# A change to a kernel

A Trainium2 kernel in raw Bass. Each change is traced through the code before it is run; then its result is given, and at the end why.

## The inputs

From the reference program:

~~~python
kernel_name = 'mk_perceiver_d1_seqx_r4_9c0083'
~~~

The reference program's inputs, by name, type and shape:

~~~text
x: float32 [2, 256, 256]
ctx_1024: float32 [2, 4096, 256]
L0_xattn_w_q: float32 [256, 1024]
L0_xattn_w_k: float32 [256, 1024]
L0_xattn_w_v: float32 [256, 1024]
L0_xattn_w_o: float32 [1024, 256]
L0_attn_Wq: float32 [256, 1024]
L0_attn_Wkv: float32 [256, 2048]
L0_attn_Wo: float32 [1024, 256]
L0_attn_pre_proj: float32 [16, 16]
L0_attn_post_proj: float32 [16, 16]
L0_attn_mem_k: float32 [16, 16, 64]
L0_attn_mem_v: float32 [16, 16, 64]
L0_ffn_w_gate: float32 [768, 256]
L0_ffn_w_up: float32 [768, 256]
L0_ffn_w_down: float32 [256, 768]
~~~

## The kernel

This version passes the check below. Parts that the changes do not touch are left out, as marked.

~~~python
from contextlib import ExitStack
import concourse.bass as bass
from concourse import mybir
F32 = mybir.dt.float32
F32R = mybir.dt.float32r
ALU = mybir.AluOpType
ACT = mybir.ActivationFunctionType
X = mybir.AxisListType.X
P = 128
BATCH, SEQ, D = 2, 256, 256
CTX = 4096
HEADS, DH = 16, 64
INNER = HEADS * DH
TOK_TILES = BATCH * SEQ // P
QT = SEQ // P
DC = D // P
PAIRS = HEADS // 2
SCALE = DH ** -0.5
# ... lines 19 to 26 left out
    def sem(self, name):
        return self.stack.enter_context(self.nc.semaphore(name))
def wait_past(eng, sem, value):
    if not isinstance(value, int) or value > 0:
        eng.wait_ge(sem, value)
NORMALISED = 3 * TOK_TILES
def normalise_rows(dve, x, out, stats, moments, chain, inverse_std):
    n = 0
    for t in range(TOK_TILES):
        dve.bn_stats(stats[:, t, :], x[:, t, :]).then_inc(chain, 1)
    n += TOK_TILES
    dve.wait_ge(chain, n)
    for t in range(TOK_TILES):
        dve.bn_aggr(moments[:, t, :], stats[:, t, :]).then_inc(chain, 1)
    n += TOK_TILES
    dve.wait_ge(inverse_std, 3)
    for t in range(TOK_TILES):
        dve.tensor_scalar(out[:, t, :], x[:, t, :], moments[:, t, 0:1], moments[:, t, 1:2],
                          ALU.subtract, ALU.mult).then_inc(chain, 1)
    assert n + TOK_TILES == NORMALISED
def invert_std(pool, moments, power, chain, inverse_std):
    pool.memset(power[:, :], -0.5).then_inc(inverse_std, 1)
    pool.wait_ge(chain, 2 * TOK_TILES)
    pool.tensor_scalar(moments[:, :, 1], moments[:, :, 1], EPS, None, ALU.add).then_inc(inverse_std, 1)
    pool.wait_ge(inverse_std, 2)
    pool.tensor_tensor(moments[:, :, 1], moments[:, :, 1], power[:, :], ALU.pow).then_inc(inverse_std, 1)
def cross_attention(nc, x, ctx_in, w_q, w_k, w_v, w_o, x_res, ident):
    CHUNK = 512
    STEPS = CTX // CHUNK
# ... lines 56 to 63 stand in the diff
        ctx_rows = r.sbuf("ctx_rows", [P, 2, LOAD, D])
        ctxT_hi = r.sbuf("ctxT_hi", [P, DC, CTX], F32R)
        ctxT_lo = r.sbuf("ctxT_lo", [P, DC, CTX], F32R)
        k_split = r.sbuf("k_split", [P, 2, CTX], F32R)
        k_ones = r.sbuf("k_ones", [P, 2, CTX], F32R)
        v_rows = r.sbuf("v_rows", [P, CTX // P, 2 * DH])
# ... lines 70 to 75 stand in the diff
        xnT = r.sbuf("xnT", [P, DC, BATCH * SEQ])
        stats = r.sbuf("stats", [P, TOK_TILES, 6])
        moments = r.sbuf("moments", [P, TOK_TILES, 2])
        power = r.sbuf("power", [P, TOK_TILES])
        w_raw = r.sbuf("w_raw", [P, 3, DC, 2 * DH])
        w_hi = r.sbuf("w_hi", [P, 2, DC, 2 * DH], F32R)
        w_lo = r.sbuf("w_lo", [P, 2, DC, 2 * DH], F32R)
        wq_pair = r.sbuf("wq_pair", [P, DC, 2 * DH])
        wo_pair = r.sbuf("wo_pair", [P, D])
        step_max = r.sbuf("step_max", [P, QT, 2, STEPS])
        row_max = r.sbuf("row_max", [P, QT, 2])
        neg_max = r.sbuf("neg_max", [P, QT, P])
        recip = r.sbuf("recip", [P, SEQ])
        outT = r.sbuf("outT", [P, SEQ])
        ones = r.sbuf("ones", [P, DH])
        scores = [r.psum("scores_a", [P, 2, CHUNK]), r.psum("scores_b", [P, 2, CHUNK])]
        k_ps = [r.psum("k_ps0", [P, CHUNK]), r.psum("k_ps1", [P, CHUNK])]
        v_ps = r.psum("v_ps", [P, CHUNK])
# ... lines 94 to 102 stand in the diff
        xT_made = r.sem("xT_made")
        xT_copied = r.sem("xT_copied")
        ctxT_made = r.sem("ctxT_made")
        ctx_high = r.sem("ctx_high")
        ctx_low = r.sem("ctx_low")
        w_high = r.sem("w_high")
        w_low = r.sem("w_low")
        wq_copied = r.sem("wq_copied")
        q_made = r.sem("q_made")
        q_high = r.sem("q_high")
        q_low = r.sem("q_low")
        k_made = r.sem("k_made")
        k_high = r.sem("k_high")
        k_low = r.sem("k_low")
        k_copied = r.sem("k_copied")
        vT_made = r.sem("vT_made")
        vT_copied = r.sem("vT_copied")
        v_made = r.sem("v_made")
        v_copied = r.sem("v_copied")
        pre_made = r.sem("pre_made")
        max_done = r.sem("max_done")
        max_chain = r.sem("max_chain")
        maxT_made = r.sem("maxT_made")
        max_ready = r.sem("max_ready")
        scores_made = r.sem("scores_made")
        exp_done = r.sem("exp_done")
        sum_done = r.sem("sum_done")
        fold_done = r.sem("fold_done")
        pv_done = r.sem("pv_done")
        den_made = r.sem("den_made")
        recip_done = r.sem("recip_done")
        outT_ready = r.sem("outT_ready")
        y_made = r.sem("y_made")
        y_added = r.sem("y_added")
        def vT_bank(j):
# ... lines 138 to 164 stand in the diff
            return b - 1 if is_first(i) else b
        x_tiles = x.rearrange("b (t p) d -> p (b t) d", p=P)
        ctx_tiles = ctx_in.rearrange("b (p t) d -> b p t d", p=P)
# ... lines 168 to 188 stand in the diff
        @block.gpsimd
# ... lines 190 to 209 stand in the diff
            def copy_v(it, j):
                act.wait_ge(v_made, STEPS * it + j + 1)
# ... lines 212 to 221 stand in the diff
                        act.activation(q_twice[half:half + DH, h, :], v_ps[h * DH:(h + 1) * DH, 0:SEQ],
                                       ACT.Copy).then_inc(q_high, 1)
                for j in range(STEPS + 1):
                    if j < STEPS:
                        keys = slice(j * CHUNK, (j + 1) * CHUNK)
                        act.wait_ge(k_made, STEPS * it + j + 1)
                        ps = k_ps[j % 2]
                        act.activation(k_split[0:DH, A, keys], ps[0:DH, :], ACT.Copy).then_inc(k_high, 1)
                        act.activation(k_split[DH:P, B, keys], ps[DH:P, :], ACT.Copy).then_inc(k_high, 1)
                    if j > 0:
                        keys = slice((j - 1) * CHUNK, j * CHUNK)
                        act.wait_ge(k_high, 2 * (STEPS * it + j))
                        act.activation(k_ones[0:DH, A, keys], k_split[0:DH, A, keys].bitcast(F32), ACT.Copy
                                       ).then_inc(k_copied, 1)
                        act.activation(k_ones[DH:P, B, keys], k_split[DH:P, B, keys].bitcast(F32), ACT.Copy
                                       ).then_inc(k_copied, 1)
                    if j > 2:
                        copy_vT(it, j - 3)
                    if j > 3:
                        copy_v(it, j - 4)
                copy_vT(it, STEPS - 2)
                copy_v(it, STEPS - 3)
                act.wait_ge(maxT_made, it + 1)
                act.activation(q_low_max[DH:P, A, :], k_ps[0][DH:P, 0:SEQ], ACT.Copy).then_inc(max_ready, 1)
                copy_v(it, STEPS - 2)
                copy_vT(it, STEPS - 1)
                for j in range(STEPS):
                    for h in (A, B):
                        n = 2 * (STEPS * it + j) + h
                        act.wait_ge(scores_made, n + 1)
                        if j >= 2 or not is_first(it):
                            act.wait_ge(sum_done, n - 3)
                            act.wait_ge(pv_done, STEPS * it + j - 1)
                        act.activation(probs[:, j % 2, h, :], flat_scores[h], ACT.Exp, scale=SCALE
                                       ).then_inc(exp_done, 1)
                    if j == 0:
                        copy_v(it, STEPS - 1)
                    if next_group(b, i, j) is not None:
                        context_high(act, next_group(b, i, j))
                if next_group(b, i, STEPS) is not None:
# ... lines 262 to 270 stand in the diff
            dve.wait_ge(x_loaded, 16)
            normalise_rows(dve, x_res, xn, stats, moments, norm_chain, inverse_std)
            def divide(before):
                dve.wait_ge(den_made, before + 1)
                dve.reciprocal(recip[:, :], out_ps[:, 0:SEQ]).then_inc(recip_done, 1)
                dve.wait_ge(recip_done, before + 1)
                wait_past(dve, y_made, before)
                dve.tensor_tensor(outT[:, :], out_ps[:, SEQ:2 * SEQ], recip[:, :], ALU.mult).then_inc(outT_ready, 1)
            def add_output(before, b):
                dve.wait_ge(y_made, before + 1)
                dst = x_res[:, b * QT:(b + 1) * QT, :]
                dve.tensor_tensor(dst, dst, out_ps[:, :].rearrange("p (t d) -> p t d", t=QT), ALU.add
                                  ).then_inc(y_added, 1)
            def body(it, b, i):
                def low_queries():
                    dve.wait_ge(q_high, 4 * it + 4)
                    dve.tensor_tensor(q_low_max[0:DH, A, :], v_ps[0:DH, 0:SEQ], q_twice[0:DH, A, :].bitcast(F32),
                                      ALU.subtract).then_inc(q_low, 1)
                    dve.tensor_tensor(q_low_max[DH:P, B, :], v_ps[DH:P, 0:SEQ], q_twice[DH:P, B, :].bitcast(F32),
                                      ALU.subtract).then_inc(q_low, 1)
                if not is_first(it):
                    divide(it - 1)
                for j in range(STEPS + 1):
                    if j < STEPS:
                        keys = slice(j * CHUNK, (j + 1) * CHUNK)
                        n = STEPS * it + j
                        ps = k_ps[j % 2]
                        dve.wait_ge(k_high, 2 * n + 1)
                        dve.tensor_tensor(k_split[DH:P, A, keys], ps[0:DH, :], k_split[0:DH, A, keys].bitcast(F32),
                                          ALU.subtract).then_inc(k_low, 1)
                        dve.wait_ge(k_high, 2 * n + 2)
                        dve.tensor_tensor(k_split[0:DH, B, keys], ps[DH:P, :], k_split[DH:P, B, keys].bitcast(F32),
                                          ALU.subtract).then_inc(k_low, 1)
                    if j == 1 and not is_first(it):
                        add_output(it - 1, last_batch(b, i))
                    if j > 0:
                        for h in (A, B):
                            dve.wait_ge(pre_made, 2 * (STEPS * it + j - 1) + h + 1)
                            dve.tensor_reduce(step_max[:, :, 1 - h, j - 1], scores[h][:, :, :], X, ALU.max
                                              ).then_inc(max_done, 1)
                    if j == 2:
                        low_queries()
                dve.wait_ge(max_done, 2 * STEPS * (it + 1))
                dve.tensor_reduce(row_max[:, :, :], step_max[:, :, :, :], X, ALU.max).then_inc(max_chain, 1)
                dve.wait_ge(max_chain, 2 * it + 1)
                dve.tensor_scalar(neg_max[:, :, 0:P:DH], row_max[:, :, :], -1.0, None, ALU.mult
                                  ).then_inc(max_chain, 1)
                dve.wait_ge(maxT_made, it + 1)
                dve.tensor_copy(q_low_max[0:DH, B, :], k_ps[0][0:DH, 0:SEQ]).then_inc(max_ready, 1)
                for j in range(STEPS):
                    for h in (A, B):
                        n = 2 * (STEPS * it + j) + h
                        dve.wait_ge(exp_done, n + 1)
                        if j == 0:
                            dve.tensor_copy(prob_sum[:, h, :], probs[:, 0, h, :]).then_inc(sum_done, 1)
                        else:
                            dve.wait_ge(sum_done, n - 1)
                            dve.tensor_tensor(prob_sum[:, h, :], prob_sum[:, h, :], probs[:, j % 2, h, :], ALU.add
                                              ).then_inc(sum_done, 1)
                    if next_group(b, i, j) is not None:
                        context_low(dve, next_group(b, i, j))
                dve.wait_ge(sum_done, 2 * STEPS * (it + 1))
                half = KT * SEQ // 2
                dve.tensor_tensor(prob_sum[:, :, 0:half], prob_sum[:, :, 0:half], prob_sum[:, :, half:2 * half],
                                  ALU.add).then_inc(fold_done, 1)
                dve.wait_ge(fold_done, 2 * it + 1)
                dve.tensor_tensor(prob_sum[:, :, 0:SEQ], prob_sum[:, :, 0:SEQ], prob_sum[:, :, SEQ:2 * SEQ],
                                  ALU.add).then_inc(fold_done, 1)
# ... lines 339 to 345 stand in the diff
                            dve.wait_ge(xT_made, c + 1)
                            dve.tensor_copy(xnT[:, c, :], k_ps[c][:, :]).then_inc(xT_copied, 1)
                pairs_of_batch(dve, b, body)
            divide(BATCH * PAIRS - 1)
            add_output(BATCH * PAIRS - 1, BATCH - 1)
        @block.tensor
# ... lines 352 to 371 stand in the diff
                for c in range(DC):
                    for t in range(TOK_TILES):
                        last = pe.transpose(k_ps[c][:, t * P:(t + 1) * P], xn[:, t, c * P:(c + 1) * P], ident[:, :])
                    last.then_inc(xT_made, 1)
            def project_q(it, b):
                pe.wait_ge(wq_copied, it + 1)
                for c in range(DC):
                    last = mm(v_ps[:, 0:SEQ], wq_pair[:, c, :], xnT[:, c, b * SEQ:(b + 1) * SEQ],
                              start=(c == 0), stop=(c == DC - 1))
                last.then_inc(q_made, 1)
            def project(out, kind, keys):
                passes = [(w, s, c) for w, s in ((w_hi, ctxT_lo), (w_lo, ctxT_hi), (w_hi, ctxT_hi)) for c in range(DC)]
                for n, (w, s, c) in enumerate(passes):
                    last = mm(out, w[:, kind, c, :], s[:, c, keys], start=(n == 0), stop=(n == len(passes) - 1))
                return last
            def project_k(it, j):
                project(k_ps[j % 2][:, :], 0, slice(j * CHUNK, (j + 1) * CHUNK)).then_inc(k_made, 1)
            def project_vT(it, j):
                if j == 0:
                    wait_past(pe, y_added, it)
                elif vT_bank(j) is vT_bank(j - 1):
                    pe.wait_ge(vT_copied, STEPS * it + j)
                else:
                    pe.wait_ge(vT_copied, STEPS * it + j - 1)
                project(vT_bank(j)[:, :], 1, slice(j * CHUNK, (j + 1) * CHUNK)).then_inc(vT_made, 1)
            def transpose_v(it, j):
                pe.wait_ge(vT_copied, STEPS * it + j + 1)
# ... lines 399 to 402 left out
                for t in range(KT):
                    last = pe.transpose(v_bank(j)[:, t * P:(t + 1) * P], vT_sb[j % 2][:, t * P:(t + 1) * P], ident[:, :])
                last.then_inc(v_made, 1)
            def scores_for_max(it, j):
                keys = slice(j * CHUNK, (j + 1) * CHUNK)
                for h in (A, B):
# ... lines 409 to 413 left out
                    for qt in range(QT):
                        last = mm(scores[h][:, qt, :], q_twice[:, h, qt * P:(qt + 1) * P], k_split[:, h, keys],
                                  start=True, stop=True)
                    last.then_inc(pre_made, 1)
            def scores_by_keys(it, j, h):
                if j > 0:
                    pe.wait_ge(exp_done, 2 * (STEPS * it + j - 1) + h + 1)
                for t in range(KT):
                    keys = slice((j * KT + t) * P, (j * KT + t + 1) * P)
                    out = flat_scores[h][:, t * SEQ:(t + 1) * SEQ]
                    mm(out, k_split[:, h, keys], q_twice[:, h, :], start=True, stop=False)
                    last = mm(out, k_ones[:, h, keys], q_low_max[:, h, :], start=False, stop=True)
                last.then_inc(scores_made, 1)
            def product_with_v(it, j):
                if j == 0:
                    pe.wait_ge(v_copied, STEPS * (it + 1))
                pe.wait_ge(exp_done, 2 * (STEPS * it + j) + 2)
                for t in range(KT):
                    for h in (A, B):
                        last = mm(out_ps[h * DH:(h + 1) * DH, SEQ:2 * SEQ],
                                  v_rows[:, j * KT + t, h * DH:(h + 1) * DH],
                                  probs[:, j % 2, h, t * SEQ:(t + 1) * SEQ],
                                  start=(j == 0 and t == 0), stop=(j == STEPS - 1 and t == KT - 1))
                last.then_inc(pv_done, 1)
            def sum_over_keys(it):
                pe.wait_ge(fold_done, 2 * it + 2)
                for h in (A, B):
                    last = mm(out_ps[h * DH:(h + 1) * DH, 0:SEQ], ones[:, :], prob_sum[:, h, 0:SEQ],
                              start=True, stop=True)
                last.then_inc(den_made, 1)
            def project_output(it):
                pe.wait_ge(outT_ready, it + 1)
                pe.wait_ge(wo_loaded, 16 * (it + 1))
                for qt in range(QT):
                    last = mm(out_ps[:, qt * D:(qt + 1) * D], outT[:, qt * P:(qt + 1) * P], wo_pair[:, :],
                              start=True, stop=True)
                last.then_inc(y_made, 1)
            def body(it, b, i):
                project_q(it, b)
                if not is_first(it):
                    sum_over_keys(it - 1)
                pe.wait_ge(w_low, it + 1)
# ... lines 456 to 464 stand in the diff
                        project_vT(it, j - 3)
                    if j > 3:
                        transpose_v(it, j - 4)
                scores_for_max(it, STEPS - 2)
                project_vT(it, STEPS - 3)
                transpose_v(it, STEPS - 4)
                scores_for_max(it, STEPS - 1)
                project_vT(it, STEPS - 2)
                transpose_v(it, STEPS - 3)
                project_vT(it, STEPS - 1)
                pe.wait_ge(max_chain, 2 * it + 2)
                for qt in range(QT):
                    last = pe.transpose(k_ps[0][:, qt * P:(qt + 1) * P], neg_max[:, qt, :], ident[:, :])
                last.then_inc(maxT_made, 1)
                transpose_v(it, STEPS - 2)
                pe.wait_ge(q_low, 2 * it + 2)
                pe.wait_ge(max_ready, 2 * it + 2)
                pe.wait_ge(k_copied, 2 * STEPS * (it + 1))
                for j in range(STEPS):
                    for h in (A, B):
                        scores_by_keys(it, j, h)
                    if j == 0:
                        transpose_v(it, STEPS - 1)
                    if j > 0:
                        product_with_v(it, j - 1)
                    if next_group(b, i, j) is not None:
                        transpose_context(next_group(b, i, j))
                product_with_v(it, STEPS - 1)
# ... lines 493 to 506 stand in the diff
MEM = 16
KEYS = MEM + SEQ
ROWS = P // HEADS
GPS = 2
STEP_ROWS = GPS * ROWS
SA_STEPS = SEQ // STEP_ROWS
RING = 3
LOW = -3.0e38
FF = 768
FC = FF // P
BLOCK = 32
NB = FF * D // P // BLOCK
W_MAX = 2.0 ** 3 - 1.0
ROUND = 1.5 * 2.0 ** 23
TINY = 1e-12
WT_BANKS = FF * D // P // 512
GATE, UP, DOWN = range(3)
W_OPS = 9
W_PARTS = 6
def load_ffn_weight(sp, dst, w, loaded):
    sp.dma_start(dst.rearrange("p (t i) -> p t i", t=w.shape[0] // P),
                 w.rearrange("(t p) i -> p t i", p=P)).then_inc(loaded, 16)
def quantise_weight(dve, part, w, scales, chain, done):
    blocks = [P, NB, BLOCK]
    w = w.rearrange("p (b k) -> p b k", k=BLOCK)
    top, bottom, scale, inverse = (scales[:, n, :] for n in range(4))
# ... lines 533 to 543 left out
    elif part == 3:
        dve.wait_ge(chain, done + 5)
        dve.tensor_tensor(w, w, inverse.unsqueeze(2).to_broadcast(blocks), ALU.mult).then_inc(chain, 1)
# ... lines 547 to 551 left out
    else:
        dve.wait_ge(chain, done + 8)
        dve.tensor_tensor(w, w, scale.unsqueeze(2).to_broadcast(blocks), ALU.mult).then_inc(chain, 1)
def transpose_weight(pe, w, row_tiles, k, out, ident):
    width = FF * D // P // row_tiles
    c, t = k // row_tiles, k % row_tiles
    return pe.transpose(out, w[:, t * width + c * P:t * width + (c + 1) * P], ident[:, :])
def self_attention(nc, w_q, w_kv, w_o, pre_proj, post_proj, mem_k, mem_v, w_gate, w_up, hidden_wT,
                   x_res, ident):
    with ExitStack() as stack:
        r = Resources(nc, stack)
        shared = r.sbuf("shared", [P, 3 * HEADS * P])
        wq_sb = shared[:, 0:DC * INNER].rearrange("p (c n) -> p c n", c=DC)
        wkv_sb = shared[:, DC * INNER:3 * DC * INNER].rearrange("p (c n) -> p c n", c=DC)
# ... lines 566 to 574 left out
        xnT = normed[:, TOK_TILES * D:].rearrange("p (c n) -> p c n", c=DC)
# ... lines 576 to 582 left out
        memk_sb = r.sbuf("memk_sb", [P, 2, DH])
        memv_sb = r.sbuf("memv_sb", [MEM, HEADS, DH])
# ... lines 585 to 601 left out
        bank = [r.psum(f"bank{n}", [P, 2, 512]) for n in range(4)]
# ... lines 603 to 611 left out
        inverse_std = r.sem("inverse_std2")
# ... lines 613 to 645 left out
        def projection_bank(n):
            return bank[n % 4 if n < NQK else 2 + n % 2][:, 0, :]
        def hidden_bank(n):
            return bank[2 + n // 2 % 2][:, n % 2, :]
# ... lines 650 to 655 left out
        def _(sp):
            sp.dma_start(wq_sb, w_q.rearrange("(c p) n -> p c n", p=P)).then_inc(wq_in, 16)
            sp.dma_start(wkv_sb, w_kv.rearrange("(c p) n -> p c n", p=P)).then_inc(wkv_in, 16)
            sp.dma_start(proj_sb[:, 0, :], pre_proj).then_inc(small_in, 16)
            sp.dma_start(proj_sb[:, 1, :], post_proj).then_inc(small_in, 16)
            sp.dma_start(memv_sb[:, :, :], mem_v.rearrange("h m d -> m h d")).then_inc(small_in, 16)
            for pair in range(PAIRS):
                sp.dma_start(memk_sb[pair * MEM:(pair + 1) * MEM, :, :],
                             mem_k[2 * pair:2 * pair + 2].rearrange("h m d -> m h d")).then_inc(small_in, 16)
            for n, w in ((GATE, w_gate), (UP, w_up)):
                load_ffn_weight(sp, hidden_w[n], w, hidden_in)
            sp.dma_start(wo_sb[:, :, :], w_o.rearrange("(c p) n -> p c n", p=P)).then_inc(wo_in, 16)
            for b in range(BATCH):
                for t in range(QT):
                    if b > 0:
                        sp.wait_ge(mix_made, (b - 1) * SA_STEPS + (t + 1) * SA_STEPS // QT)
                    for h in range(HEADS):
                        n = (b * QT + t) * PAIRS + h // 2
                        sp.wait_ge(dots_copied[n % 2], n // 2 + 1)
                        keys = dot_keys(t)
                        sp.dma_start(grouped[h * ROWS:(h + 1) * ROWS, t, :, 0:keys],
                                     dots_sb[:, h, 0:keys]).then_inc(regrouped[h // 2], 16)
        @block.gpsimd
        def _(pool):
# ... lines 680 to 689 left out
            invert_std(pool, moments, power, norm_chain, inverse_std)
            pool.wait_ge(inverse_std, 3)
            pool.memset(q_padded[DH:P, 0:HEADS:2, :], 0.0).then_inc(zeroed, 1)
            pool.wait_ge(zeroed, 1)
            pool.memset(q_padded[0:DH, 1:HEADS:2, :], 0.0).then_inc(zeroed, 1)
            pool.wait_ge(zeroed, 2)
            for n in range(BATCH * SA_STEPS):
                s = n % SA_STEPS
                keys = step_keys(s)
                if n >= RING:
                    pool.wait_ge(post_made, n - RING + 1)
                if s < RING:
                    pool.memset(expd[:, n % RING, :, keys:KEYS], 0.0).then_inc(tail_zero, 1)
# ... lines 703 to 706 left out
        def copy_projection(copy, n):
            kind, m = projections[n]
            src = projection_bank(n)
            if kind == Q:
                queries = src.rearrange("p (t g r) -> p t g r", g=P // ROWS, r=ROWS)
                for half in range(2):
                    rows = slice(half * DH, (half + 1) * DH)
# ... lines 714 to 720 left out
        def copy_dots(eng, scaled_copy, n):
            t = n // PAIRS % QT
            pair = n % PAIRS
            keys = dot_keys(t)
# ... lines 725 to 727 left out
            scaled_copy(dots_sb[:, 2 * pair:2 * pair + 2, 0:keys], bank[n % 2][:, :, 0:keys]
# ... lines 729 to 732 left out
        def mixed_source(n, rows, half, at):
            return bank[0][0:rows, half, at:at + GPS * P].rearrange("p (g k r) -> p g k r", g=GPS, k=HEADS)
        @block.scalar
        def _(act):
            def copy(out, src):
                return act.activation(out, src, ACT.Copy)
            def scaled_copy(out, src):
                return act.activation(out, src, ACT.Copy, scale=SCALE)
# ... lines 741 to 744 left out
            def exponentials(n):
                keys = step_keys(n % SA_STEPS)
# ... lines 747 to 750 left out
                for g in range(GPS):
                    act.activation(expd[:, n % RING, g, 0:keys], bank[1 + n % RING][:, g, 0:keys], ACT.Exp,
# ... lines 753 to 768 left out
            for b in range(BATCH):
# ... lines 770 to 779 left out
                for n in range(b * PAIRS, (b + 1) * PAIRS):
                    act.wait_ge(out_made, n + 1)
                    copy(outT[:, n % PAIRS, :], bank[2 + n % 2][:, 0, 0:SEQ]).then_inc(out_copied, 1)
        @block.vector
        def _(dve):
            normalise_rows(dve, x_res, xn, stats, moments, norm_chain, inverse_std)
            for c in range(DC):
                dve.wait_ge(xT_made, c + 1)
                dve.tensor_copy(xnT[:, c, :], bank[0][:, c, :]).then_inc(xT_copied, 1)
            dve.tensor_reduce(same_row[:, :], ident[:, :].rearrange("p (h r) -> p r h", r=ROWS), X, ALU.add
                              ).then_inc(kron_chain, 1)
            dve.wait_ge(kron_made, 1)
            dve.tensor_copy(rep[:, :, :].rearrange("p a k -> p (a k)"), bank[3][:, 0, 0:2 * HEADS]
                            ).then_inc(kron_chain, 1)
            dve.wait_ge(memk_made, 1)
            for b in range(BATCH):
                dve.tensor_copy(kT[:, :, b, 0:MEM], bank[3][:, 1, 0:P].rearrange("p (k m) -> p k m", m=MEM)
                                ).then_inc(memk_copied, 1)
            dve.wait_ge(kron_chain, 2)
            for n in range(2):
                dve.tensor_tensor(kron[:, n, :, :], rep[:, n, :].unsqueeze(2).to_broadcast([P, HEADS, ROWS]),
                                  same_row[:, :].unsqueeze(1).to_broadcast([P, HEADS, ROWS]), ALU.mult
# ... lines 802 to 821 left out
            def maximum(n):
                keys = step_keys(n % SA_STEPS)
                ps = bank[1 + n % RING]
                dve.wait_ge(mix_made, n + 1)
                last = ps[:, :, keys - STEP_ROWS:keys]
                dve.tensor_tensor(last, last, causal[:, :, :], ALU.add).then_inc(masked, 1)
                dve.wait_ge(masked, n + 1)
                dve.tensor_reduce(top[:, n % RING, :], ps[:, :, 0:keys], X, ALU.max).then_inc(top_done, 1)
# ... lines 830 to 851 left out
            for b in range(BATCH):
# ... lines 853 to 865 left out
                for n in range(b * QT, (b + 1) * QT):
                    dve.wait_ge(y_made, n + 1)
                    dve.tensor_tensor(x_res[:, n, :], x_res[:, n, :], bank[2 + n % 2][:, 1, 0:D], ALU.add
                                      ).then_inc(y_added, 1)
        @block.tensor
        def _(pe):
            mm = pe.matmul
            pe.wait_ge(norm_chain, NORMALISED)
            for c in range(DC):
                for t in range(TOK_TILES):
                    last = pe.transpose(bank[0][:, c, t * P:(t + 1) * P], xn[:, t, c * P:(c + 1) * P], ident[:, :])
                last.then_inc(xT_made, 1)
            pe.wait_ge(xT_copied, DC)
            pe.wait_ge(wq_in, 16)
            def small_constants():
                pe.wait_ge(small_in, 16 * (3 + PAIRS))
                pe.wait_ge(consts, 3 + GPS * STEP_ROWS)
                mm(bank[3][:, 0, 0:2 * HEADS], spread[:, :], proj_sb[:, :, :].rearrange("p a k -> p (a k)"),
                   start=True, stop=True).then_inc(kron_made, 1)
                pe.transpose(bank[3][:, 1, 0:P], memk_sb[:, :, :].rearrange("p a d -> p (a d)"), ident[:, :]
                             ).then_inc(memk_made, 1)
            def project(n):
# ... lines 888 to 896 left out
                for c in range(DC):
# ... lines 898 to 901 left out
                    else:
                        at = INNER + (m % 2) * 512
                        w, a = xnT[:, c, (m // 2) * P:(m // 2 + 1) * P], wkv_sb[:, c, at:at + 512]
                    last = mm(projection_bank(n), w, a, start=(c == 0), stop=(c == DC - 1))
                last.then_inc(proj_made, 1)
            def dots(n):
                t, b, pair = n // PAIRS % QT, n // PAIRS // QT, n % PAIRS
                keys = dot_keys(t)
                if n >= 2:
                    pe.wait_ge(dots_copied[n % 2], (n - 2) // 2 + 1)
                for half in range(2):
                    tokens = (b * QT + t) * P
                    last = mm(bank[n % 2][:, half, 0:keys], q_padded[:, 2 * pair + half, tokens:tokens + P],
                              kT[:, pair, b, 0:keys], start=True, stop=True)
                last.then_inc(dots_made, 1)
            def mix(n):
                b, s = n // SA_STEPS, n % SA_STEPS
                keys = step_keys(s)
# ... lines 920 to 924 left out
                for g in range(GPS):
                    group = s * GPS + g
                    last = mm(bank[1 + n % RING][:, g, 0:keys], kron[:, 0, :, :].rearrange("p k r -> p (k r)"),
                              grouped[:, group // (P // ROWS), group % (P // ROWS), 0:keys], start=True, stop=True)
                last.then_inc(mix_made, 1)
            def post(n):
# ... lines 931 to 936 left out
                for g in range(GPS):
                    e, k = expd[:, n % RING, g, :], kron_scaled[:, n % RING, g, :]
                    mm(bank[0][0:MEM, 1, (GPS + g) * P:(GPS + g + 1) * P], e[:, 0:MEM], k, start=True, stop=True)
                    last = mm(bank[0][:, 0, g * P:(g + 1) * P], e[:, MEM:MEM + P], k, start=True, stop=True)
                    if s >= SA_STEPS // QT:
                        last = mm(bank[0][:, 1, g * P:(g + 1) * P], e[:, MEM + P:KEYS], k, start=True, stop=True)
                last.then_inc(post_made, 1)
            def product_with_v(n):
# ... lines 945 to 947 left out
                for half in range(2):
                    k = 2 * pair + half
                    out = bank[2 + n % 2][half * DH:(half + 1) * DH, 0, :]
                    mm(out[:, 0:SEQ], memv_sb[:, k, :], mixed_mem[:, k, :], start=True, stop=False)
                    mm(out[:, 0:SEQ], v_sb[:, b * QT, k * DH:(k + 1) * DH], mixed[0][:, k, :], start=False, stop=False)
                    last = mm(out[:, P:SEQ], v_sb[:, b * QT + 1, k * DH:(k + 1) * DH], mixed[1][:, k, :],
                              start=False, stop=True)
                last.then_inc(out_made, 1)
            def output(n):
                for pair in range(PAIRS):
                    last = mm(bank[2 + n % 2][:, 1, 0:D], outT[:, pair, n % QT * P:(n % QT + 1) * P], wo_sb[:, pair, :],
# ... lines 959 to 974 left out
            for m in (GATE, UP):
                pe.wait_ge(hidden_chain, (m + 1) * W_OPS)
                for k in range(4 * WT_BANKS):
                    at = m * WT_BANKS + k // 4
                    if k % 4 == 0 and at >= 4:
                        pe.wait_ge(hidden_copied, at - 3)
                    last = transpose_weight(pe, hidden_w[m], FC, k, hidden_bank(at)[:, k % 4 * P:(k % 4 + 1) * P], ident)
# ... lines 982 to 1006 left out
def gated_ffn(nc, w_down, hidden_wT, x_res, out, ident):
# ... lines 1008 to 1011 left out
    with ExitStack() as stack:
# ... lines 1013 to 1017 left out
        xqT = r.sbuf("xqT", [P, DC, N])
# ... lines 1019 to 1027 left out
        bank = [r.psum(f"ffn_bank{n}", [P, 512]) for n in range(8)]
        w_in = r.sem("w_in3")
        norm_chain = r.sem("norm_chain3")
        inverse_std = r.sem("inverse_std3")
# ... lines 1032 to 1054 left out
        INPUT, GATES, UPS, GATED, PRODUCT = range(5)
        CHUNKS = [TOK_TILES * D // 512, FC, FC, FC, FC]
        BEFORE = [sum(CHUNKS[:n]) for n in range(6)]
        PIECES = [1, 3, 0, 3, TOK_TILES]
# ... lines 1059 to 1068 left out
        thirds = [slice(k * FC // 3, (k + 1) * FC // 3) for k in range(3)]
# ... lines 1070 to 1082 left out
        def hidden_bank(n):
            return bank[n % 6]
        block = stack.enter_context(nc.Block())
        @block.sync
        def _(sp):
            load_ffn_weight(sp, w_down_sb[:, :], w_down, w_in)
            for t in range(TOK_TILES):
                sp.wait_ge(y_added, t + 1)
                sp.dma_start(out.rearrange("b (t p) d -> p (b t) d", p=P)[:, t, :], x_res[:, t, :]).then_inc(stored, 16)
            sp.wait_ge(stored, 16 * TOK_TILES)
        @block.gpsimd
        def _(pool):
            pool.memset(round_bias[:, :], ROUND).then_inc(bias_ready, 1)
            invert_std(pool, moments, power, norm_chain, inverse_std)
            for n in range(5):
                pool.wait_ge(top_found, n + 1)
                pool.partition_all_reduce(limits[:, n, BOTH:BOTH + 1], limits[:, n, TOP:TOP + 1], P,
                                          bass.bass_isa.ReduceOp.max).then_inc(peak, 1)
# ... lines 1101 to 1106 left out
        def _(act):
# ... lines 1108 to 1116 left out
            for which, place in ((GATES, gate), (UPS, up)):
                for c in range(FC):
                    n = (which - GATES) * FC + c
                    act.wait_ge(hidden_made, n + 1)
                    act.activation(place[:, c, :], hidden_bank(n)[:, :], ACT.Copy).then_inc(hidden_copied, 1)
                    magnitudes(which, c, hidden_bank(n)[:, :])
                    if which == UPS and c % 2 == 1:
                        n = c // 2
                        act.wait_ge(wT_made, n + 1)
                        act.activation(downT[:, 2 * n:2 * n + 2, :].rearrange("p c d -> p (c d)"),
                                       bank[6 + n % 2][:, :], ACT.Copy).then_inc(wT_copied, 1)
            for k, piece in enumerate(thirds):
# ... lines 1129 to 1131 left out
            for k, piece in enumerate(thirds):
# ... lines 1133 to 1144 left out
        def _(dve):
# ... lines 1146 to 1160 left out
            def round_pieces(which):
                for m, k in order(which):
                    if m == 1 and k > 0 and which in (GATED, PRODUCT):
                        before = PIECES[GATED] - 1 if which == PRODUCT else 0
                        dve.wait_ge(first_pass, before + k)
# ... lines 1166 to 1175 left out
            normalise_rows(dve, x_res, xn, stats, moments, norm_chain, inverse_std)
# ... lines 1177 to 1181 left out
            for c in range(DC):
                dve.wait_ge(xqT_made, c + 1)
                dve.tensor_copy(xqT[:, c, :], bank[6 + c][:, :]).then_inc(xqT_copied, 1)
# ... lines 1185 to 1194 left out
            for m in (1, 2):
                for k, piece in enumerate(thirds):
# ... lines 1197 to 1200 left out
            for m, (one, two, op_one, op_two) in enumerate(passes):
                for k, piece in enumerate(thirds):
# ... lines 1203 to 1220 left out
            for t in range(TOK_TILES):
                dve.wait_ge(y_made, t + 1)
                dve.tensor_tensor(x_res[:, t, :], x_res[:, t, :], bank[t][:, 0:D], ALU.add).then_inc(y_added, 1)
        @block.tensor
        def _(pe):
            mm = pe.matmul
            pe.wait_ge(q_chain, ROUNDED[INPUT])
            for c in range(DC):
                for t in range(TOK_TILES):
                    last = pe.transpose(bank[6 + c][:, t * P:(t + 1) * P], xn[:, t, c * P:(c + 1) * P], ident[:, :])
                last.then_inc(xqT_made, 1)
            pe.wait_ge(xqT_copied, DC)
            for n in range(2 * FC):
# ... lines 1234 to 1236 left out
                w = hidden_wT[:, n // FC, :].rearrange("p (c f) -> p c f", c=DC)
                for c in range(DC):
                    last = mm(hidden_bank(n)[:, :], w[:, c, n % FC * P:(n % FC + 1) * P], xqT[:, c, :],
                              start=(c == 0), stop=(c == DC - 1))
                last.then_inc(hidden_made, 1)
                if n >= FC and n % 2 == 1:
                    at = (n - FC) // 2
                    pe.wait_ge(w_chain, W_OPS)
                    if at >= 2:
                        pe.wait_ge(wT_copied, at - 1)
                    for k in range(4):
                        last = transpose_weight(pe, w_down_sb[:, :], DC, at * 4 + k,
                                                bank[6 + at % 2][:, k * P:(k + 1) * P], ident)
# ... lines 1250 to 1253 left out
            for t in range(TOK_TILES):
                pe.wait_ge(q_chain, pass_count(PRODUCT, 2, t))
                for c in range(FC):
                    last = mm(bank[t][:, 0:D], sig[:, c, t * P:(t + 1) * P], downT[:, c, :],
                              start=(c == 0), stop=(c == FC - 1))
                last.then_inc(y_made, 1)
def load_identity(nc, ident):
    with ExitStack() as stack:
# ... lines 1262 to 1265 left out
        def _(pool):
            pool.memset(ident[:, :], 0.0).then_inc(cleared, 1)
            pool.wait_ge(cleared, 1)
            pool.affine_select(out=ident[:, :], in_=ident[:, :], compare_op=ALU.not_equal, fill=1.0, base=0,
                               pattern=[[-1, P]], channel_multiplier=1).then_inc(cleared, 1)
            pool.wait_ge(cleared, 2)
def perceiver_layer(nc, x, ctx_1024, x_w_q, x_w_k, x_w_v, x_w_o, a_w_q, a_w_kv, a_w_o, pre_proj, post_proj,
                    mem_k, mem_v, w_gate, w_up, w_down, out):
    with ExitStack() as stack:
        r = Resources(nc, stack)
        ident = r.sbuf("ident", [P, P])
        x_res = r.sbuf("x_res", [P, TOK_TILES, D])
        load_identity(nc, ident)
        cross_attention(nc, x, ctx_1024, x_w_q, x_w_k, x_w_v, x_w_o, x_res, ident)
        hidden_wT = r.sbuf("hidden_wT", [P, 2, FF * D // P])
        self_attention(nc, a_w_q, a_w_kv, a_w_o, pre_proj, post_proj, mem_k, mem_v, w_gate, w_up, hidden_wT,
                       x_res, ident)
        gated_ffn(nc, w_down, hidden_wT, x_res, out, ident)
# ... lines 1284 to 1287 left out
def kernel(**inputs):
# ... lines 1289 to 1298 left out
    for i, (shape, dtype) in enumerate(_OUTS):
# ... lines 1300 to 1305 left out
~~~

## The check

Each version is built for the chip and then run in the instruction-level simulator with its race detector on. The run must end, and the outputs must be finite and agree with the reference within bounds. A version can fail by a data race, a semaphore race, a deadlock, NaN or inf, wrong values, a read of memory that it has not written, or a refusal by the build. The simulator fills memory that was never written with NaN and refuses most reads of bytes that still belong to an earlier tile.

## Change 1, to the kernel above

~~~diff
--- before.py
+++ after.py
@@ -56,8 +56,6 @@
     KT = CHUNK // P
     LOAD = 4
     LOADS = CTX // P // LOAD
-    GROUP = 4
-    GROUPS = CTX // P // GROUP
     A, B = 0, 1
     with ExitStack() as stack:
         r = Resources(nc, stack)
@@ -70,6 +68,7 @@
         q_twice = r.sbuf("q_twice", [P, 2, SEQ], F32R)
         q_low_max = r.sbuf("q_low_max", [P, 2, SEQ], F32R)
         probs = r.sbuf("probs", [P, 2, 2, KT * SEQ])
+        more_rows = [probs[:, n, h, :].rearrange("p (t d) -> p t d", t=LOAD) for n in range(2) for h in range(2)]
         vT_sb = [probs[:, n, A, 0:CHUNK] for n in range(2)]
         prob_sum = r.sbuf("prob_sum", [P, 2, KT * SEQ])
         xn = prob_sum[:, 0, :].rearrange("p (t d) -> p t d", t=TOK_TILES)
@@ -94,9 +93,11 @@
         out_ps = r.psum("out_ps", [P, CHUNK])
         flat_scores = [s[:, :, :].rearrange("p a b -> p (a b)") for s in scores]
         x_loaded = r.sem("x_loaded")
-        ctx_loaded = [r.sem("ctx_loaded0"), r.sem("ctx_loaded1")]
+        SLOTS = 2 + len(more_rows)
+        ctx_loaded = [r.sem(f"ctx_loaded{slot}") for slot in range(SLOTS)]
         w_loaded = r.sem("w_loaded")
         wo_loaded = r.sem("wo_loaded")
+        ones_a = r.sem("ones_a")
         consts_ready = r.sem("consts_ready")
         norm_chain = r.sem("norm_chain")
         inverse_std = r.sem("inverse_std")
@@ -138,27 +139,35 @@
             return k_ps[1] if j == STEPS - 2 else out_ps
         def v_bank(j):
             return k_ps[1] if j == STEPS - 1 else v_ps
+        def slot_of(n):
+            slots = [m % SLOTS if m < LOADS else m % 2 for m in range(n + 1)]
+            return slots[n], slots[:n].count(slots[n])
+        def rows_of(n):
+            slot = slot_of(n)[0]
+            return ctx_rows[:, slot, :, :] if slot < 2 else more_rows[slot - 2]
+        def load_before(n):
+            return max(m for m in range(n) if slot_of(m)[0] == slot_of(n)[0])
         def pairs_of_batch(eng, b, body):
             body(b * PAIRS, b, 0)
             with eng.Fori(1, PAIRS - 1) as i:
                 body(b * PAIRS + i, b, i)
             body((b + 1) * PAIRS - 1, b, PAIRS - 1)
         def context_banks(n):
-            return [k_ps[c][:, :] if n >= GROUPS else scores[n % 2][:, c, :] for c in range(DC)]
+            return [k_ps[c][:, :] if n >= LOADS else scores[n % 2][:, c, :] for c in range(DC)]
         def context_high(act, n):
             act.wait_ge(ctxT_made, n + 1)
             for c, bank in enumerate(context_banks(n)):
-                act.activation(ctxT_hi[:, c, n % GROUPS * CHUNK:(n % GROUPS + 1) * CHUNK], bank, ACT.Copy
+                act.activation(ctxT_hi[:, c, n % LOADS * CHUNK:(n % LOADS + 1) * CHUNK], bank, ACT.Copy
                                ).then_inc(ctx_high, 1)
         def context_low(dve, n):
-            keys = slice(n % GROUPS * CHUNK, (n % GROUPS + 1) * CHUNK)
+            keys = slice(n % LOADS * CHUNK, (n % LOADS + 1) * CHUNK)
             for c, bank in enumerate(context_banks(n)):
                 dve.wait_ge(ctx_high, DC * n + c + 1)
                 dve.tensor_tensor(ctxT_lo[:, c, keys], bank, ctxT_hi[:, c, keys].bitcast(F32), ALU.subtract
                                   ).then_inc(ctx_low, 1)
         def next_group(b, i, j):
             last_pair = isinstance(i, int) and i == PAIRS - 1 and b < BATCH - 1
-            return (b + 1) * GROUPS + j - 1 if last_pair and j > 0 else None
+            return (b + 1) * LOADS + j - 1 if last_pair and j > 0 else None
         def is_first(it):
             return isinstance(it, int) and it == 0
         def last_batch(b, i):
@@ -168,21 +177,26 @@
         block = stack.enter_context(nc.Block())
         @block.sync
         def _(sp):
+            def load_weights(i):
+                cols = bass.ds(i * 2 * DH, 2 * DH)
+                for n, w in enumerate((w_q, w_k, w_v)):
+                    sp.dma_start(w_raw[:, n, :, :], w[:, cols].rearrange("(c p) n -> p c n", p=P)
+                                 ).then_inc(w_loaded, 16)
             sp.dma_start(x_res[:, :, :], x_tiles).then_inc(x_loaded, 16)
             for b in range(BATCH):
-                for n in range(LOADS):
-                    at = b * LOADS + n
-                    if at >= 2:
-                        sp.wait_ge(ctxT_made, (at - 1) * LOAD // GROUP)
-                    sp.dma_start(ctx_rows[:, at % 2, :, :],
-                                 ctx_tiles[b, :, n * LOAD:(n + 1) * LOAD, :]).then_inc(ctx_loaded[at % 2], 16)
+                for n in range(b * LOADS, (b + 1) * LOADS):
+                    slot, before = slot_of(n)
+                    if before > 0:
+                        sp.wait_ge(ctxT_made, load_before(n) + 1)
+                    tiles = slice(n % LOADS * LOAD, (n % LOADS + 1) * LOAD)
+                    sp.dma_start(rows_of(n), ctx_tiles[b, :, tiles, :]).then_inc(ctx_loaded[slot], 16)
+                    if n == SLOTS - 1:
+                        load_weights(0)
                 def body(it, b, i):
                     wait_past(sp, w_low, it)
                     wait_past(sp, wq_copied, it)
-                    cols = bass.ds(i * 2 * DH, 2 * DH)
-                    for n, w in enumerate((w_q, w_k, w_v)):
-                        sp.dma_start(w_raw[:, n, :, :], w[:, cols].rearrange("(c p) n -> p c n", p=P)
-                                     ).then_inc(w_loaded, 16)
+                    if not is_first(it):
+                        load_weights(i)
                     wait_past(sp, y_made, it)
                     sp.dma_start(wo_pair[:, :], w_o[bass.ds(i * P, P), :]).then_inc(wo_loaded, 16)
                 pairs_of_batch(sp, b, body)
@@ -190,20 +204,31 @@
         def _(pool):
             pool.memset(neg_max[:, :, :], 0.0).then_inc(consts_ready, 1)
             pool.memset(ones[:, :], 1.0).then_inc(consts_ready, 1)
+            pool.wait_ge(consts_ready, 2)
+            pool.memset(k_ones[DH:P, A, :].bitcast(F32), 0.0).then_inc(consts_ready, 1)
+            pool.wait_ge(consts_ready, 3)
             invert_std(pool, moments, power, norm_chain, inverse_std)
-            for s in (0, 1):
-                pool.memset(k_ones[:, s, :].bitcast(F32), 0.0).then_inc(consts_ready, 1)
+            pool.wait_ge(inverse_std, 3)
+            pool.memset(k_ones[0:DH, B, :].bitcast(F32), 0.0).then_inc(consts_ready, 1)
             pool.wait_ge(consts_ready, 4)
-            pool.memset(k_ones[DH:DH + 1, A, :].bitcast(F32), 1.0).then_inc(consts_ready, 1)
             pool.memset(k_ones[0:1, B, :].bitcast(F32), 1.0).then_inc(consts_ready, 1)
             def body(it, b, i):
                 pool.wait_ge(w_high, it + 1)
                 pool.tensor_tensor(w_lo[:, :, :, :], w_raw[:, 1:3, :, :], w_hi[:, :, :, :].bitcast(F32),
                                    ALU.subtract).then_inc(w_low, 1)
+            pool.wait_ge(consts_ready, 5)
             for b in range(BATCH):
                 pairs_of_batch(pool, b, body)
         @block.scalar
         def _(act):
+            act.wait_ge(consts_ready, 3)
+            act.activation(k_ones[DH:DH + 1, A, :], ones[DH:DH + 1, 0:1].to_broadcast([1, CTX]), ACT.Copy
+                           ).then_inc(ones_a, 1)
+            def split_weights(it):
+                act.wait_ge(w_loaded, 48 * it + 48)
+                wait_past(act, v_made, STEPS * it)
+                act.activation(w_hi[:, :, :, :], w_raw[:, 1:3, :, :], ACT.Copy).then_inc(w_high, 1)
+                act.activation(wq_pair[:, :, :], w_raw[:, 0, :, :], ACT.Copy).then_inc(wq_copied, 1)
             def copy_vT(it, j):
                 act.wait_ge(vT_made, STEPS * it + j + 1)
                 act.activation(vT_sb[j % 2], vT_bank(j)[:, :], ACT.Copy).then_inc(vT_copied, 1)
@@ -212,10 +237,8 @@
                 act.activation(v_rows[:, j * KT:(j + 1) * KT, :], v_bank(j)[:, :].rearrange("p (t d) -> p t d", t=KT),
                                ACT.Copy).then_inc(v_copied, 1)
             def body(it, b, i):
-                act.wait_ge(w_loaded, 48 * it + 48)
-                wait_past(act, v_made, STEPS * it)
-                act.activation(w_hi[:, :, :, :], w_raw[:, 1:3, :, :], ACT.Copy).then_inc(w_high, 1)
-                act.activation(wq_pair[:, :, :], w_raw[:, 0, :, :], ACT.Copy).then_inc(wq_copied, 1)
+                if not is_first(it):
+                    split_weights(it)
                 act.wait_ge(q_made, it + 1)
                 for h in (A, B):
                     for half in (0, DH):
@@ -262,9 +285,11 @@
                     context_high(act, next_group(b, i, STEPS))
             for b in range(BATCH):
                 if b == 0:
-                    for n in range(GROUPS):
+                    for n in range(LOADS):
                         context_high(act, n)
-                    act.wait_ge(consts_ready, 6)
+                        if n == LOADS - 3:
+                            split_weights(0)
+                    act.wait_ge(consts_ready, 5)
                 pairs_of_batch(act, b, body)
         @block.vector
         def _(dve):
@@ -339,7 +364,7 @@
                 if next_group(b, i, STEPS) is not None:
                     context_low(dve, next_group(b, i, STEPS))
             for b in range(BATCH):
-                for n in range(GROUPS if b == 0 else 0):
+                for n in range(LOADS if b == 0 else 0):
                     context_low(dve, n)
                     if n == 3:
                         for c in range(DC):
@@ -352,20 +377,16 @@
         def _(pe):
             mm = pe.matmul
             def transpose_context(n):
-                b, g = n // GROUPS, n % GROUPS
-                if g % (LOAD // GROUP) == 0:
-                    load = n * GROUP // LOAD
-                    pe.wait_ge(ctx_loaded[load % 2], 16 * (load // 2 + 1))
-                if n >= GROUPS:
+                slot, before = slot_of(n)
+                pe.wait_ge(ctx_loaded[slot], 16 * (before + 1))
+                if n >= LOADS:
                     pe.wait_ge(ctx_low, DC * n)
                 elif n >= 2:
                     pe.wait_ge(ctx_low, DC * (n - 1))
-                for t in range(GROUP):
-                    tile = g * GROUP + t
-                    slot = (b * LOADS + tile // LOAD) % 2
+                for t in range(LOAD):
                     for c in range(DC):
                         last = pe.transpose(context_banks(n)[c][:, t * P:(t + 1) * P],
-                                            ctx_rows[:, slot, tile % LOAD, c * P:(c + 1) * P], ident[:, :])
+                                            rows_of(n)[:, t, c * P:(c + 1) * P], ident[:, :])
                 last.then_inc(ctxT_made, 1)
             def transpose_x():
                 pe.wait_ge(norm_chain, NORMALISED)
@@ -456,9 +477,13 @@
                 for j in range(STEPS):
                     if j >= 2:
                         pe.wait_ge(k_low, 2 * (STEPS * it + j - 1))
+                    if is_first(i):
+                        pe.wait_ge(ctx_low, DC * (j + 1 if b == 0 else (b + 1) * LOADS))
                     project_k(it, j)
                     if j == 1 and not is_first(it):
                         project_output(it - 1)
+                    if j == 2 and is_first(i):
+                        pe.wait_ge(ctx_low, DC * (b + 1) * LOADS)
                     if j > 1:
                         scores_for_max(it, j - 2)
                     if j > 2:
@@ -493,14 +518,14 @@
                 if next_group(b, i, STEPS) is not None:
                     transpose_context(next_group(b, i, STEPS))
             for b in range(BATCH):
-                for n in range(GROUPS if b == 0 else 0):
+                for n in range(LOADS if b == 0 else 0):
                     transpose_context(n)
                     if n == 2:
                         transpose_x()
                 if b == 0:
                     pe.wait_ge(xT_copied, DC)
-                    pe.wait_ge(consts_ready, 6)
-                pe.wait_ge(ctx_low, DC * (b + 1) * GROUPS)
+                    pe.wait_ge(consts_ready, 5)
+                    pe.wait_ge(ones_a, 1)
                 pairs_of_batch(pe, b, body)
             sum_over_keys(BATCH * PAIRS - 1)
             project_output(BATCH * PAIRS - 1)
~~~

### Trace

1. The diff in order, without judgement.
 - `GROUP`/`GROUPS` go; `LOADS` replaces them.
 - `more_rows`: four views on `probs`.
 - `ctx_loaded` grows to `SLOTS` semaphores; `ones_a` is new.
 - `slot_of`, `rows_of` and `load_before` map loads to slots; `context_banks`, `context_high`, `context_low` and `next_group` use `LOADS`.
 - SP: new slot waits, and `load_weights(0)` issued early.
 - Pool: smaller memsets of `k_ones`, `consts_ready` ends at 5.
 - ACT: writes row `DH` of `k_ones`; `split_weights(0)` issued early.
 - DVE: loop bound only.
 - PE: `transpose_context` by slot; the `ctx_low` wait moves into the step loop.

2. Constants: CHUNK = 512, STEPS = 8, KT = 4, LOAD = 4, LOADS = 4096/128/4 = 8. The old GROUPS was also 8, so the renames in `context_high`, `context_low` and `next_group` keep every number. `next_group` gives 8..15 for j = 1..8 in the last pair of batch 0.

3. `more_rows`: `probs` has shape [128, 2, 2, 1024], so each view holds 1024 elements, split as 4 x 256, the shape of one load. SLOTS = 2 + 4 = 6. `ctx_rows` keeps its two slots, and no SBUF space is added.

4. Slots by hand: loads 0..7 take 0,1,2,3,4,5,0,1; loads 8..15 take 0,1,0,1,0,1,0,1. `before` is 0 for loads 0..5, 1 for loads 6 and 7, 2 for loads 8 and 9, and 5 for loads 14 and 15.
 - Load 6 waits `ctxT_made` >= 1 (load 0 consumed), load 7 waits >= 2.
 - Load 8 has `load_before` = 6 and waits >= 7. Load 10 waits >= 9, load 15 waits >= 14.
 Each overwrite follows the last transpose that read the slot. Matmuls complete in program order according to the Trainium skill's TensorE page, so the increment on the last transpose covers the group.

5. Can two DMAs in flight share one `ctx_loaded` semaphore? Load 6 is issued only after PE passed the wait of 16 for load 0, so the value is 16 before it starts. PE waits 16*(1+1) = 32 for load 6 and 48 for load 8. Only one transfer per slot is ever outstanding. That matches the one-semaphore-per-slot rule of the DMA page of the Trainium skill.

6. Does the `probs` alias collide with its other users? Slots 2..5 receive only loads 2..5. The earliest other writes to `probs` are `copy_vT`, into `probs[:, n, A, 0:CHUNK]`, after `vT_made`; and the exponentials, after `scores_made`. Both increments come from PE instructions behind all eight transposes in PE's program order, and those transposes waited for the loads. `probs[:, :, B]` (slots 3 and 5) is first written by an exponential. `xn` lives in `prob_sum`, a separate tensor. No read of load data can follow an overwrite.

7. Weights: `load_weights(0)` fires at n = 5 only, in batch 0, with no earlier occupant of `w_raw`. SP body(0) then skips it. At `it` = 8, `is_first(it)` is false, so the column block 0 is loaded again. ACT runs `split_weights(0)` after `context_high(act, 5)` and skips it in body(0); `w_loaded` >= 48 needs all three transfers. From `it` = 1, SP waits `w_low` and `wq_copied` at `it` before overwriting, covering both Pool's and ACT's reads. Counts of `w_high` and `wq_copied` remain one per iteration.

8. `k_ones` initialisation. Needed rows: `[0:DH, A]` and `[DH:P, B]` are written by ACT from `k_split` and guarded by `k_copied`. `[DH:P, A]` is zeroed by the third Pool memset that raises `consts_ready`; `[0:DH, B]` by the fourth, with row 0 set to 1.0 by the fifth, after `pool.wait_ge(consts_ready, 4)`. No row is left unwritten.
 Could `consts_ready` >= 3 be met by other increments? Pool waits for 2 before the third memset and for 3 before moving on, so 3 means neg_max, ones and A's zeros are complete.

9. ACT's new write: `k_ones[DH:DH+1, A, :]` from `ones[DH:DH+1, 0:1].to_broadcast([1, CTX])`. Both operands are in SBUF and start at partition 64; the source is filled by the second memset. 4096 elements lie below ScalarE's 64K limit. The output is F32R through a Copy, as in ACT's other F32R writes. The overlap with Pool's zeros is ordered by the wait of 3; Pool's later memsets touch plane B only. PE waits `ones_a` >= 1 and `consts_ready` >= 5, so all constant writes precede its reads. The sum of memsets that raise `consts_ready` is 2 + 1 + 1 + 1 = 5, agreeing with every wait.

10. Does the early Pool section deadlock? `invert_std` waits `chain` from DVE, which waits `x_loaded`; DVE's normalise waits `inverse_std` 3 from Pool. ACT waits only for the third memset. PE's `transpose_x` needs `norm_chain`. No circle arises. The added `pool.wait_ge(inverse_std, 3)` follows Pool's own increment.

11. The moved `ctx_low` wait, `it` = 0. The prologue's n = 7 transpose already needs `ctx_low` >= 12, so groups 0..5 are split. Step j = 0 waits 2, j = 1 waits 4, j = 2 waits 6; each covers the 512 columns that `project_k(0, j)` reads from hi and lo, since the low part of a group follows its high part. Are the `scores` banks free when `scores_for_max(0, 0)` writes them? Before it, `j == 2 and is_first(i)` waits DC*8 = 16, so both last groups have been read by ACT and DVE.
 The unguarded interval writes `v_ps`, `k_ps[0]` and `k_ps[1]`. Those are different banks from scores, and `xT_copied` released `k_ps`.

12. Batch 1, `it` = 8: groups 8..15 sit in `k_ps`. Before project_k j = 0, PE waits 2*16 = 32, so every `k_ps` reader has finished. `project_q` and `sum_over_keys(7)` now precede that wait, but write `v_ps` and `out_ps`. The `v_copied` wait in `product_with_v` of `it` = 7 released `v_ps`, and `fold_done` gates the second. For i in the Fori range the waits are absent; earlier body(0) satisfied them.
 DVE finishes `context_low(15)` before body(8)'s divide, without needing anything PE withholds.

13. Progress across the early weights: PE body(0) waits `wq_copied` 1, set after `context_high(5)`, which needs six transposes that PE has issued. Pool's `w_low` needs `w_high` from the same place. ACT then proceeds to groups 6 and 7 independently of body(0). SP's loads 6 and 7 wait only for PE transposes 0 and 1. At the batch edge, SP reaches load 8 after `y_made` 7, which PE posts at j = 1 of body(7), before it needs load 8.

14. Lines 399-402 and 409-413 are left out and unchanged; nothing printed depends on altered counts there. The riskiest new access is the load of context rows into `probs`, closed by PE's `ctx_loaded[slot]` wait followed by `vT_made` and `scores_made`; the second is the later `ctx_low` wait, closed by the `j == 2` line. No fault was found; the forecast is a pass.

Verdict before the run: it passes the check (chance of passing: 90 in 100).

### Result

The version passed the check.

## Why change 1 passed

A near version failed with a data race:

~~~text
PsumBankConflict: PSUM bank conflict (core 0): PE WRITE(k_ps0) and the earlier DVE READ(k_ps0) both use PSUM bank 4, partitions 0-31, and nothing orders them: the earlier instruction is DVE instruction #506 and engine PE is only synchronized with DVE instructions through #505.
Prior Instruction I-1996 : DVE TensorTensor wait:S[ctx_high]>=31 out=[dt.float32r@ctxT_lo_set+3584:[[8192, 128], [1, 512]]] in=[dt.float32@k_ps0_set:[[512, 128], [1, 512]], dt.float32@ctxT_hi_set+3584:[[8192, 128], [1, 512]]] op=AluOpType.subtract  update:S[ctx_low]++1
[cut]
~~~

From that version to this one:

~~~diff
--- before.py
+++ after.py
@@ -479,5 +479,5 @@
                         pe.wait_ge(k_low, 2 * (STEPS * it + j - 1))
                     if is_first(i):
-                        pe.wait_ge(ctx_low, DC * (b * LOADS + j + 1))
+                        pe.wait_ge(ctx_low, DC * (j + 1 if b == 0 else (b + 1) * LOADS))
                     project_k(it, j)
                     if j == 1 and not is_first(it):
~~~

The easiest place to break is the batch edge. The change removes `pe.wait_ge(ctx_low, DC * (b + 1) * GROUPS)`, which held PE before each batch, and puts waits inside the step loop. Batch 0's prologue splits groups 0 to 7 out of the `scores` banks. Groups 8 to 15 instead use `k_ps`, by `k_ps[c][:, :] if n >= LOADS`, and `project_k(8, 0)` is the next to write `k_ps[0]`.

The last transpose, of group 15, waits only for `ctx_low` >= 2 * 15 = 30. The DVE read of `k_ps[0]` for group 15 makes 31, that of `k_ps[1]` makes 32. PE must therefore have 31 before `project_k(8, 0)` and 32 before `project_k(8, 1)`. `DC * (j + 1 if b == 0 else (b + 1) * LOADS)` gives 32 at b = 1.

The near version waited `DC * (b * LOADS + j + 1)`, which is 18 at j = 0: already met, so it ordered nothing new. Its message names the DVE subtract waiting `ctx_high` >= 31, at column 3584 = 7 * 512, hence group 15, c = 0. PE was synchronized only through #505, likely the second fold, which stands just before group 15's subtract in DVE's order and which `sum_over_keys(7)` awaits by `fold_done`; the increment to 30 comes before the folds.

The deciding rule is the message's: a PE write and a DVE read of one bank must be ordered. The PSUM page says the same for one bank and quadrant. In batch 0 the smaller per-step count suffices, and the `j == 2` wait of 16 guards the `scores` banks.

On a chip. No chip run of this version is shown, and a pass in the simulator leaves that open.

The trace in hindsight. The forecast was right. Step 12 decided it: "PE waits 2*16 = 32, so every `k_ps` reader has finished" is the line the near version lacked.

False words:
- Step 9, "Pool's later memsets touch plane B only": `invert_std` also memsets `power` after the third memset.
- Step 10, "ACT waits only for the third memset": ACT later waits `consts_ready` >= 5, behind Pool's `inverse_std` wait of 3. No cycle follows.
- Step 12, "earlier body(0) satisfied them": in batch 1 `body(8, ...)` does, with 32; body(0) reaches 16.
- Step 14, "closed by the `j == 2` line": that closes batch 0's `scores` banks; for `k_ps` in batch 1 the wait before `project_k` closes it.

Step 14 ranked the `probs` loads riskiest and leaned on left-out lines. The pass settles both doubts for the simulator only.

To carry over. When one wait before a loop is replaced by per-step counts, check each step's count both for the data it reads and for the last reader of every PSUM bank it overwrites, separately for each batch if the banks differ.
